# A change to a kernel

A Trainium2 kernel in raw Bass. Each change is traced through the code before it is run; then its result is given, and at the end why.

## The inputs

From the reference program:

~~~python
kernel_name = 'mk_conv_seq_d2_conv_nchw64_4b49e2'
~~~

The reference program's inputs, by name, type and shape:

~~~text
x: float32 [8, 64, 128, 128]
L0_conv_Wq: float32 [64, 64]
L0_conv_bq: float32 [64]
L0_conv_Wk: float32 [64, 64]
L0_conv_bk: float32 [64]
L0_conv_dw0: float32 [64, 1, 5, 1]
L0_conv_bdw0: float32 [64]
L0_conv_pw0: float32 [64, 64]
L0_conv_bpw0: float32 [64]
L0_conv_g0: float32 [64]
L0_conv_be0: float32 [64]
L0_conv_dw1: float32 [64, 1, 1, 5]
L0_conv_bdw1: float32 [64]
L0_conv_pw1: float32 [64, 64]
L0_conv_bpw1: float32 [64]
L0_conv_g1: float32 [64]
L0_conv_be1: float32 [64]
L0_conv_Wh: float32 [64, 128]
L0_conv_bh: float32 [64]
L0_conv_Wo: float32 [64, 64]
L0_conv_bo: float32 [64]
L0_conv_Wp: float32 [64, 64]
L0_conv_bp: float32 [64]
L0_conv_gn: float32 [64]
L0_conv_bn_: float32 [64]
L1_conv_in_proj_w: float32 [256, 64]
L1_conv_conv_w: float32 [128, 4]
L1_conv_conv_b: float32 [128]
L1_conv_x_proj_w: float32 [36, 128]
L1_conv_dt_proj_w: float32 [128, 4]
L1_conv_dt_proj_b: float32 [128]
L1_conv_A_log: float32 [128, 16]
L1_conv_D: float32 [128]
L1_conv_out_proj_w: float32 [64, 128]
L1_conv_proj_w: float32 [64, 64]
L1_conv_proj_b: float32 [64]
L1_conv_ln_g: float32 [64]
L1_conv_ln_b: float32 [64]
~~~

## The kernel

This version passes the check below. Parts that the changes do not touch are left out, as marked.

~~~python
import math
from contextlib import ExitStack
import numpy as np
import concourse.bass as bass
from concourse import mybir
F32 = mybir.dt.float32
BF16 = mybir.dt.bfloat16
ALU = mybir.AluOpType
ACT = mybir.ActivationFunctionType
AX = mybir.AxisListType
LN_EXP = "natural_log_exp_and_others"
P = 128
B, C, H, W = 8, 64, 128, 128
HP, WP = H // 2, W // 2
N = HP * WP
# ... lines 16 to 22 stand in the diff
TAPS = 4
EPS = 1e-5
INV_STD = float(1.0 / np.sqrt(1.0 + 1e-5))
TILES = B * H * W // TB
TPI = TILES // B
PAIRS = TPI // 2
# ... lines 29 to 35 stand in the diff
    ("bpw0", 64, 1), ("g1", 64, 1), ("be1", 64, 1), ("bpw1", 64, 1), ("bo", 128, 64),
    ("gn", 128, 64), ("bn", 128, 64), ("gavg", 64, 64), ("eps", 128, 1),
# ... lines 38 to 45 left out
    _o += _c
NCOL = _o
# ... lines 48 to 54 stand in the diff
        def psum(name):
            return ctx.enter_context(nc.psum_tensor(name, [P, TB], F32))
        def sem(name):
            return ctx.enter_context(nc.semaphore(name))
# ... lines 59 to 64 stand in the diff
        xb = sb("xb", [P, PADH * WP])
# ... lines 66 to 82 stand in the diff
        rden = sb("rden", [P, 4])
# ... lines 84 to 92 left out
        gapf = sb("gapf", [P, 1])
        dwq = sb("dwq", [P, 5])
        woq = sb("woq", [64, 2 * C - 1])
        bov = sb("bov", [P, 2 * C - 1])
        gq = sb("gq", [64, C - 1])
        sbr = sb("sbr", [64, 2])
        pws = sb("pws", [64, 2, 64])
# ... lines 100 to 117 stand in the diff
        pooled = [sem(f"pooled{i}") for i in range(2)]
        tap_v = sem("tap_v")
        tap_x = sem("tap_x")
        tap_h = sem("tap_h")
        setup_v = sem("setup_v")
        setup_p = sem("setup_p")
# ... lines 124 to 133 stand in the diff
        v_mm = sem("v_mm")
# ... lines 135 to 149 stand in the diff
        o_done = sem("o_done")
        zt_mm = sem("zt_mm")
        z_step = sem("z_step")
        var_done = sem("var_done")
        ln_step = sem("ln_step")
# ... lines 155 to 157 left out
        def queries(p, ch, lo=0, hi=P):
            return qlast[p][lo:hi, :] if ch == NQ - 1 else qf[lo:hi, ch * TB:ch * TB + TB]
        block = ctx.enter_context(nc.Block())
# ... lines 161 to 172 stand in the diff
                        for h in range(2):
                            sp.dma_start(xin[s][64 * h:64 * h + 64, :, :].rearrange("p h w -> p (h w)"),
                                         x[b, :, bass.ds((c2 * 2 + s) * 2048, 2048)]).then_inc(x_in[s], 16)
            def store_zn(b, chunks):
                for j in chunks:
                    s = j % 2
                    sp.wait_ge(zn_ready[s], b * (NQ // 2) + j // 2 + 1)
# ... lines 180 to 190 stand in the diff
            for s in range(2):
                sp.wait_ge(zn_out[s], 16 * B * NQ // 2)
            sp.wait_ge(pads_out, 16 * (1 + TAIL // 64))
        @block.gpsimd
        def _(pool):
            pool.memset(zeros[:, :], 0.0).then_inc(zeroed, 1)
            pool.memset(xb[:, :], 0.0).then_inc(zeroed, 1)
# ... lines 198 to 209 stand in the diff
                        pool.wait_ge(x_in[s], (b * 4 + c2 + 1) * 32)
                        pool.wait_ge(pooled[1 - s], (b * 4 + c2 + s) * 2)
                        pool.tensor_tensor(rowsum[:, :, :], xin[s][:, 0:16:2, :], xin[s][:, 1:16:2, :],
                                           ALU.add).then_inc(rows_added, 1)
                        pool.wait_ge(rows_added, (b * 4 + c2) * 2 + s + 1)
                        pool.tensor_tensor(xv[:, bass.ds(2 + c * 8, 8), :], rowsum[0:64, :, 0:W:2],
# ... lines 216 to 221 stand in the diff
                pool.wait_ge(ph_mm, b * NQ)
                pool.wait_ge(setup_v, 4)
# ... lines 224 to 243 stand in the diff
                dve.tensor_scalar(sbr[:, i:i + 1], w(f"g{i}"), INV_STD, None, ALU.mult).then_inc(setup_v, 1)
            dve.wait_ge(setup_v, 4)
# ... lines 246 to 252 left out
            dve.tensor_scalar(bqq[:, 0:1], st[1][:, 0:1], w("bh"), C ** -0.5, ALU.add, ALU.mult).then_inc(setup_v, 1)
            dve.tensor_copy(bov[:, 0:C], w("bo")).then_inc(setup_v, 1)
            dve.wait_ge(setup_p, 3)
# ... lines 256 to 286 stand in the diff
                dve.wait_ge(z_step, g * 9 + 1)
                for qb in range(4):
                    vq = vv[p][:, j * 4 + qb, 0:C]
                    dve.scalar_tensor_tensor(z[:, qb, :], zt[:, qb, 0:C], rden[:, qb:qb + 1], vq,
                                             ALU.mult, ALU.add).then_inc(z_step, 1)
                for qb in range(4):
                    dve.wait_ge(z_step, g * 9 + 2 + qb)
                    dve.bn_stats(stats[:, qb, :], z[:, qb, :]).then_inc(z_step, 1)
                dve.wait_ge(z_step, g * 9 + 9)
# ... lines 296 to 301 stand in the diff
                    dve.tensor_scalar(zn1[:, qb, :], z[:, qb, :], mv[:, qb, 0:1], rstd[:, qb:qb + 1],
                                      ALU.subtract, ALU.mult).then_inc(ln_step, 1)
                dve.wait_ge(ln_step, g * 5 + 4)
# ... lines 305 to 310 left out
            def mean(b):
                for s in range(2):
                    dve.wait_ge(pooled[s], (b + 1) * 8)
                dve.wait_ge(tg_ready, b * 2 * NQ)
                dve.tensor_reduce(gsum[0:64, :], xv[:, 2:2 + HP, :], AX.XY, ALU.add).then_inc(gap_v, 1)
                dve.wait_ge(gap_v, b * 3 + 1)
# ... lines 317 to 398 stand in the diff
                act.copy(osb[:, :], ob[:, :]).then_inc(o_done, 1)
            def rstds(g):
                act.wait_ge(var_done, g * 4 + 4)
# ... lines 402 to 477 stand in the diff
            mm.then_inc(setup_p, 1)
            for i in range(2):
                mm = pe.matmul(st[1][:, 0:1], w(f"whT{i}"), tbr[:, i, 0:1], start=(i == 0), stop=(i == 1))
            mm.then_inc(setup_p, 1)
# ... lines 482 to 535 stand in the diff
                        for half in range(2):
# ... lines 537 to 587 stand in the diff
LAG = 3
# ... lines 589 to 595 left out
def mamba_phase(nc, zn, crow, small, sel, up, out):
    with ExitStack() as ctx:
        def sb(name, shape, dt=F32):
            return ctx.enter_context(nc.sbuf_tensor(name, shape, dt))
        def psum(name):
            return ctx.enter_context(nc.psum_tensor(name, [P, TB], F32))
        def sem(name):
            return ctx.enter_context(nc.semaphore(name))
        skip = AT["gavg"][0] - P
        wt = sb("m_small", [P, NCOL - skip])
        def w(name):
            o, r, c = AT[name]
            return wt[0:r, 0:P] if name == "ident" else wt[0:r, o - skip:o - skip + c]
# ... lines 609 to 654 left out
        small_in = sem("m_small_in")
        pe_passed = sem("m_pe_passed")
        pool_passed = sem("m_pool_passed")
# ... lines 658 to 669 left out
        v_mm = sem("m_v_mm")
# ... lines 671 to 831 left out
            dve.tensor_scalar(neg[:, :], w("ident")[0:64, 0:64], -1.0, None, ALU.mult).then_inc(ini_v, 1)
            dve.tensor_scalar(dskip[:, :], w("ident"), w("Dv"), None, ALU.mult).then_inc(ini_v, 1)
# ... lines 834 to 1025 left out
        def _(pe):
# ... lines 1027 to 1117 left out
            with pe.Fori(0, B) as b:
                with pe.Fori(0, PAIRS) as i:
                    for s in range(2):
# ... lines 1121 to 1124 left out
                        for n in range(K):
# ... lines 1126 to 1135 stand in the diff
    lo = np.floor(pos).astype(np.int32)
    hi = np.minimum(lo + 1, HP - 1)
    f = pos - lo.astype(np.float32)
# ... lines 1139 to 1149 left out
def constants():
    m = upsampling()
    colw = np.concatenate([m.T, m.T], 0)
    up = np.zeros((TPI + 4, P, 4, P), np.float32)
    for t in range(TPI + 4):
        for r, first in enumerate((-1, 0, 0, 1)):
            for half in range(2):
                row = 2 * (t % TPI) + first + half
                if 0 <= row < HP:
                    rows = slice(64 * half, 64 * half + 64)
                    up[t, rows, r] = m[4 * (t % TPI) + r, row] * colw[rows]
    sel = np.zeros((96, S, P), np.float32)
    for part in range(3):
# ... lines 1163 to 1171 stand in the diff
    from concourse.bass_utils import run_bass_kernel_spmd as _run
    a = {n: np.asarray(v) for n, v in inputs.items()}
    l0 = lambda n: a["L0_conv_" + n]
    l1 = lambda n: a["L1_conv_" + n]
# ... lines 1176 to 1182 stand in the diff
    wp_x[63, 0:64] = l0("bp")
    wp_x[63, 64] = 1
    tap = l1("conv_w")
    taps = lambda i, j: np.concatenate([np.broadcast_to(tap[:, i], (64, P)), np.broadcast_to(tap[:, j], (64, P))], 0)
# ... lines 1187 to 1193 stand in the diff
        "dw": np.concatenate([l0("dw0").reshape(64, 5), l0("dw1").reshape(64, 5)], 0),
        "bdw": col(np.concatenate([l0("bdw0"), l0("bdw1")])),
        "bq": twice(col(l0("bq"))), "bk": twice(col(l0("bk"))), "bh": twice(col(l0("bh"))),
# ... lines 1197 to 1204 left out
    small = np.zeros((P, NCOL), np.float32)
    for name, (o, r, c) in AT.items():
# ... lines 1207 to 1213 stand in the diff
    program(nc, *args, out)
    r = _run(nc, [arrays], core_ids=[0])
    return r.results[0]["out"].reshape(B, C, H, W)
~~~

## The check

Each version is built for the chip and then run in the instruction-level simulator with its race detector on. The run must end, and the outputs must be finite and agree with the reference within bounds. A version can fail by a data race, a semaphore race, a deadlock, NaN or inf, wrong values, a read of memory that it has not written, or a refusal by the build. The simulator fills memory that was never written with NaN and refuses most reads of bytes that still belong to an earlier tile.

## Change 1, to the kernel above

~~~diff
--- before.py
+++ after.py
@@ -16,7 +16,12 @@
 TB = 512
 NQ = N // TB
 KT = N // P
-MAX_ROW_T = 20
+S1_PER_PAIR = 3
+S1_FIRST = 8
+ROWS_AT = 12
+ROW_T = 28
+RSTD_T = 20
+ZT_BLOCK = 8
 PADH = HP + 4
 D = 128
 S = 16
@@ -29,7 +34,7 @@
 HEAD = 64
 TAIL = 576
 LAYOUT = [
-    ("ident", 128, 128), ("wqT", 64, 128), ("wkT", 64, 128), ("woT", 64, 64), ("wo", 64, 64), ("wp", 64, 64), ("basis", 64, 63), ("boK", 64, 128),
+    ("ident", 128, 128), ("wqk", 128, 128), ("woT", 64, 64), ("wo", 64, 64), ("wp", 64, 64), ("basis", 64, 63), ("boK", 64, 128),
     ("wpX", 128, 65),
     ("pw0", 64, 64), ("pw1", 64, 64), ("whT0", 64, 128), ("whT1", 64, 128), ("dw", 128, 5),
     ("bdw", 128, 1), ("bq", 128, 1), ("bk", 128, 1), ("bh", 128, 1), ("g0", 64, 1), ("be0", 64, 1),
@@ -48,7 +53,7 @@
 def operand(tile, name):
     o, r, c = AT[name]
     return tile[0:r, o:o + c]
-def attention_phase(nc, x, small, sel, zn):
+def attention_phase(nc, x, small, rows, zn):
     with ExitStack() as ctx:
         def sb(name, shape, dt=F32):
             return ctx.enter_context(nc.sbuf_tensor(name, shape, dt))
@@ -59,6 +64,7 @@
         last = AT["inT"][0]
         wt = sb("a_small", [P, last])
         w = lambda name: operand(wt, name)
+        erow = sb("erow", [P, P], BF16)
         zeros = sb("a_zeros", [P, C])
         xin = [sb(f"xin{i}", [P, 16, W]) for i in range(2)]
         rowsum = sb("rowsum", [P, 8, W])
@@ -66,17 +72,18 @@
         xv = xb[0:64, :].rearrange("p (h w) -> p h w", w=WP)
         xh = xb[64:128, :].rearrange("p (h w) -> p h w", w=WP + 4)
         yc = sb("yc", [P, N])
-        yg = sb("yg", [P, N])
+        yx = sb("yx", [P, TB])
         kt = [sb(f"kt{i}", [P, N]) for i in range(2)]
         qf = sb("qf", [P, N - TB])
         qlast = [sb(f"qlast{i}", [P, TB]) for i in range(2)]
-        ka = sb("ka", [P, N], BF16)
+        ka = [sb(f"ka{i}", [P, N], BF16) for i in range(2)]
         qh = sb("qh", [P, N], BF16)
         qm = sb("qm", [P, N], BF16)
         vv = [sb(f"vv{i}", [P, KT, 2 * C]) for i in range(2)]
         sg = [sb(f"sg{i}", [P, TB]) for i in range(2)]
         kb = sb("kb", [P, TB])
         prob = [sb(f"prob{i}", [P, TB]) for i in range(4)]
+        mneg = [sb(f"mneg{i}", [P, TB], BF16) for i in range(2)]
         mpart = sb("mpart", [P, 32])
         mq = sb("mq", [P, 4])
         osb = sb("osb", [P, TB])
@@ -100,18 +107,16 @@
         tbr = sb("tbr", [64, 2, 2])
         wc = sb("wc", [P, P])
         bqq = sb("bqq", [P, 2])
-        st = [psum(f"st{i}") for i in range(2)]
+        st = [psum(f"st{i}") for i in range(4)]
         s1 = [psum(f"s1{i}") for i in range(2)]
         ob = psum("ob")
-        rb = psum("rb")
-        zb = psum("zb")
-        vb = psum("vb")
-        zt = zb[:, 0:4 * (C + 1)].rearrange("p (q c) -> p q c", c=C + 1)
+        mb = psum("mb")
+        zt = mb[:, 0:4 * (C + 1)].rearrange("p (q c) -> p q c", c=C + 1)
         small_in = sem("a_small_in")
         pads_out = sem("pads_out")
         pe_passed = sem("a_pe_passed")
+        pool_passed = sem("a_pool_passed")
         dve_passed = sem("a_dve_passed")
-        pool_passed = sem("a_pool_passed")
         zeroed = sem("zeroed")
         x_in = [sem(f"x_in{i}") for i in range(2)]
         rows_added = sem("rows_added")
@@ -124,10 +129,9 @@
         setup_a = sem("setup_a")
         gap_v = sem("gap_v")
         tg_ready = sem("tg_ready")
-        q_mm = sem("q_mm")
-        k_mm = sem("k_mm")
+        qk_mm = sem("qk_mm")
         sig_done = sem("sig_done")
-        kb_done = [sem(f"kb_done{i}") for i in range(2)]
+        kb_done = sem("kb_done")
         kf_done = sem("kf_done")
         kh_done = sem("kh_done")
         ka_done = sem("ka_done")
@@ -135,15 +139,15 @@
         v_done = sem("v_done")
         gelu_done = sem("gelu_done")
         ph_mm = sem("ph_mm")
-        qf_done = [sem(f"qf_done{i}") for i in range(2)]
+        qf_done = sem("qf_done")
         qh_done = sem("qh_done")
         qm_done = sem("qm_done")
-        krow = sem("krow")
         s1_mm = sem("s1_mm")
         s1_max = sem("s1_max")
         mq_done = sem("mq_done")
         mrow_mm = sem("mrow_mm")
-        mrow_done = sem("mrow_done")
+        mh_done = sem("mh_done")
+        mneg_done = sem("mneg_done")
         st_mm = sem("st_mm")
         exp_done = sem("exp_done")
         pv_mm = sem("pv_mm")
@@ -161,12 +165,13 @@
         @block.sync
         def _(sp):
             sp.dma_start(wt[:, :], small[:, 0:last]).then_inc(small_in, 16)
+            sp.dma_start(erow[:, :], rows).then_inc(small_in, 16)
             sp.wait_ge(zeroed, 4)
             sp.dma_start(zn[0:HEAD, :], zeros[0:HEAD, :]).then_inc(pads_out, 16)
             for i in range(TAIL // 64):
                 o = HEAD + B * N + 64 * i
                 sp.dma_start(zn[o:o + 64, :], zeros[0:64, :]).then_inc(pads_out, 16)
-            def load_x(b, first):
+            def load_x(b):
                 with sp.Fori(0, 4) as c2:
                     for s in range(2):
                         sp.wait_ge(pooled[s], (b * 4 + c2) * 2)
@@ -180,11 +185,11 @@
                     dst = zn[bass.ds(HEAD + b * N + j * TB, TB), :]
                     sp.dma_start(dst.rearrange("(q p) c -> p q c", p=P),
                                  znb[s][:, :, :]).then_inc(zn_out[s], 16)
-            load_x(0, True)
-            load_x(1, False)
+            load_x(0)
+            load_x(1)
             with sp.Fori(0, B - 2) as b:
                 store_zn(b, range(NQ - 2))
-                load_x(b + 2, False)
+                load_x(b + 2)
                 store_zn(b, range(NQ - 2, NQ))
             for b in (B - 2, B - 1):
                 store_zn(b, range(NQ))
@@ -198,12 +203,7 @@
             for i in range(2):
                 pool.memset(vv[i][:, :, 2 * C - 1:2 * C], 1.0).then_inc(zeroed, 1)
             pool.wait_ge(zeroed, 4)
-            with pool.Fori(0, B) as b:
-                pool.wait_ge(tap_h, b * 5 * NQ)
-                pool.wait_ge(v_mm, b * NQ)
-                pool.wait_ge(tg_ready, b * 2 * NQ)
-                pool.wait_ge(tap_v, b * NQ * 5)
-                pool.sem_inc(pool_passed, 1)
+            def pooling(b):
                 with pool.Fori(0, 4) as c2:
                     for s in range(2):
                         c = c2 * 2 + s
@@ -216,6 +216,7 @@
                                            rowsum[0:64, :, 1:W:2], ALU.add).then_inc(pooled[s], 1)
                         pool.tensor_tensor(xh[:, bass.ds(c * 8, 8), 2:2 + WP], rowsum[64:128, :, 0:W:2],
                                            rowsum[64:128, :, 1:W:2], ALU.add).then_inc(pooled[s], 1)
+            def horizontal(b):
                 pool.wait_ge(pooled[0], (b + 1) * 8)
                 pool.wait_ge(pooled[1], (b + 1) * 8)
                 pool.wait_ge(gelu_done, b * NQ)
@@ -224,20 +225,44 @@
                 for ch in range(NQ):
                     part = slice(ch * TB, ch * TB + TB)
                     yh = yc[64:128, part].rearrange("p (h w) -> p h w", w=WP)
-                    yx = yg[64:128, part].rearrange("p (h w) -> p h w", w=WP)
+                    tx = yx[64:128, :].rearrange("p (h w) -> p h w", w=WP)
                     for k in range(5):
                         tap = dwq[64:128, k:k + 1].unsqueeze(2).broadcast_to([64, 8, WP])
-                        to = yh if k == 0 else yx
-                        if k >= 2:
+                        to = yh if k == 0 else tx
+                        if k >= 1:
                             pool.wait_ge(tap_h, (b * NQ + ch) * 5 + k)
                         pool.tensor_tensor(to, xh[:, ch * 8:ch * 8 + 8, k:k + WP], tap, ALU.mult)\
                             .then_inc(tap_h if k == 0 else tap_x, 1)
                         if k > 0:
                             pool.wait_ge(tap_x, (b * NQ + ch) * 4 + k)
                             pool.tensor_tensor(yh, yh, to, ALU.add).then_inc(tap_h, 1)
+            def rests(b, p):
+                for ch in range(NQ):
+                    cols = slice(ch * TB, ch * TB + TB)
+                    pool.wait_ge(qh_done, b * NQ + ch + 1)
+                    pool.wait_ge(ka_done, b * NQ + ch)
+                    pool.wait_ge(tap_h, (b + 1) * 5 * NQ)
+                    pool.sem_inc(pool_passed, 1)
+                    pool.tensor_tensor(qm[:, cols], queries(p, ch), qh[:, cols], ALU.subtract).then_inc(qm_done, 1)
+                    pool.wait_ge(kh_done, b * NQ + ch + 1)
+                    pool.wait_ge(qm_done, b * NQ + ch + 1)
+                    pool.tensor_tensor(ka[p][64:128, cols], kt[p][64:128, cols], ka[p][64:128, cols],
+                                       ALU.subtract).then_inc(ka_done, 1)
+            with pool.Fori(0, B // 2) as b2:
+                for p in range(2):
+                    b = b2 * 2 + p
+                    pool.wait_ge(tap_h, b * 5 * NQ)
+                    pool.wait_ge(v_mm, b * NQ)
+                    pool.wait_ge(tg_ready, b * 2 * NQ)
+                    pool.wait_ge(tap_v, b * NQ * 5)
+                    pool.wait_ge(ka_done, b * NQ)
+                    pool.sem_inc(pool_passed, 1)
+                    pooling(b)
+                    horizontal(b)
+                    rests(b, p)
         @block.vector
         def _(dve):
-            dve.wait_ge(small_in, 16)
+            dve.wait_ge(small_in, 32)
             dve.tensor_scalar(dwq[:, :], w("dw"), 0.25, None, ALU.mult).then_inc(setup_v, 1)
             dve.tensor_scalar(woq[:, 0:C], w("woT"), 0.25, None, ALU.mult).then_inc(setup_v, 1)
             for i in range(2):
@@ -256,31 +281,34 @@
             dve.tensor_copy(gq[:, :], s1[0][0:64, 0:C - 1]).then_inc(setup_v, 1)
             dve.wait_ge(setup_p, 5)
             dve.tensor_scalar(woq[:, C:2 * C - 1], s1[1][0:64, 0:C - 1], 0.25, None, ALU.mult).then_inc(setup_v, 1)
-            dve.tensor_copy(bov[:, C:2 * C - 1], vb[:, 0:C - 1]).then_inc(setup_v, 1)
-            def vertical(b, ch):
+            dve.tensor_copy(bov[:, C:2 * C - 1], mb[:, 0:C - 1]).then_inc(setup_v, 1)
+            def tap(b, ch, k):
                 yv = yc[0:64, bass.ds(ch * TB, TB)].rearrange("p (h w) -> p h w", w=WP)
-                for k in range(5):
-                    rows = xv[:, bass.ds(ch * 8 + k, 8), :]
-                    if k == 0:
-                        dve.wait_ge(gelu_done, b * NQ)
-                        dve.tensor_scalar(yv, rows, dwq[0:64, 0:1], None, ALU.mult).then_inc(tap_v, 1)
-                    else:
-                        dve.wait_ge(tap_v, (b * NQ + ch) * 5 + k)
-                        dve.scalar_tensor_tensor(yv, rows, dwq[0:64, k:k + 1], yv, ALU.mult,
-                                                 ALU.add).then_inc(tap_v, 1)
-            def maxima(g):
-                for t in range(32):
-                    dve.wait_ge(s1_mm, g * 32 + t + 1)
-                    dve.tensor_reduce(mpart[:, t:t + 1], s1[t % 2][:, :], AX.X, ALU.max).then_inc(s1_max, 1)
-                    if t % 8 == 7:
-                        qb = t // 8
-                        dve.wait_ge(s1_max, g * 32 + t + 1)
-                        if t == 7:
-                            dve.wait_ge(mrow_mm, g)
-                        dve.tensor_reduce(mq[:, qb:qb + 1], mpart[:, t - 7:t + 1], AX.X,
-                                          ALU.max).then_inc(mq_done, 1)
-            def normalise(b, p, j):
-                j2, s = j // 2, j % 2
+                rows_k = xv[:, bass.ds(ch * 8 + k, 8), :]
+                if k == 0:
+                    dve.wait_ge(ph_mm, b * NQ)
+                    dve.tensor_scalar(yv, rows_k, dwq[0:64, 0:1], None, ALU.mult).then_inc(tap_v, 1)
+                else:
+                    dve.wait_ge(tap_v, (b * NQ + ch) * 5 + k)
+                    dve.scalar_tensor_tensor(yv, rows_k, dwq[0:64, k:k + 1], yv, ALU.mult,
+                                             ALU.add).then_inc(tap_v, 1)
+            def maximum(g, t):
+                dve.wait_ge(s1_mm, g * 32 + t + 1)
+                dve.tensor_reduce(mpart[:, t:t + 1], s1[t % 2][:, :], AX.X, ALU.max).then_inc(s1_max, 1)
+                if t % 8 == 7:
+                    qb = t // 8
+                    dve.wait_ge(s1_max, g * 32 + t + 1)
+                    if t == 7:
+                        dve.wait_ge(mrow_mm, g)
+                    dve.tensor_reduce(mq[:, qb:qb + 1], mpart[:, t - 7:t + 1], AX.X,
+                                      ALU.max).then_inc(mq_done, 1)
+            def shift_row(g, par):
+                dve.wait_ge(mh_done, g + 1)
+                for lo in (32, 96):
+                    dve.scalar_tensor_tensor(mneg[par][lo:lo + 32, :], mb[lo:lo + 32, :], -1.0,
+                                             mneg[par][lo:lo + 32, :], ALU.mult,
+                                             ALU.subtract).then_inc(mneg_done, 1)
+            def quotients(b, p, j):
                 g = b * NQ + j
                 dve.wait_ge(zt_mm, g + 1)
                 dve.reciprocal(rden[:, :], zt[:, :, C]).then_inc(z_step, 1)
@@ -296,6 +324,9 @@
                 dve.sem_inc(dve_passed, 1)
                 for qb in range(4):
                     dve.bn_aggr(mv[:, qb, :], stats[:, qb, :]).then_inc(var_done, 1)
+            def normalise(b, j):
+                j2, s = j // 2, j % 2
+                g = b * NQ + j
                 dve.wait_ge(rstd_done, g + 1)
                 dve.wait_ge(var_done, g * 4 + 4)
                 for qb in range(4):
@@ -317,82 +348,79 @@
                 for half in range(2):
                     dve.tensor_scalar(gapf[64 * half:64 * half + 64, :], gsum[0:64, :], 1.0 / (16 * N), None,
                                       ALU.mult).then_inc(gap_v, 1)
-            def keys_queries(b, p):
-                kf = kt[p]
+            def keys_values(b, p, behind):
+                if behind is not None:
+                    for t in range(S1_FIRST):
+                        maximum(behind, t)
                 for ch in range(NQ):
                     g = b * NQ + ch
                     cols = slice(ch * TB, ch * TB + TB)
                     dve.wait_ge(sig_done, g + 1)
-                    dve.wait_ge(k_mm, g + 1)
+                    dve.wait_ge(qk_mm, g * 2 + 2)
                     dve.wait_ge(kf_done, g)
-                    dve.scalar_tensor_tensor(kb[:, :], s1[ch % 2][:, :], w("bk"), sg[ch % 2][:, :], ALU.add,
-                                             ALU.mult).then_inc(kb_done[ch % 2], 1)
-                    dve.wait_ge(kb_done[ch % 2], b * (NQ // 2) + ch // 2 + 1)
-                    dve.tensor_tensor(kf[:, cols], kb[:, :], kf[:, cols], ALU.add).then_inc(kf_done, 1)
+                    dve.scalar_tensor_tensor(kb[:, :], st[2 * (ch % 2) + 1][:, :], w("bk"), sg[ch % 2][:, :],
+                                             ALU.add, ALU.mult).then_inc(kb_done, 1)
+                    dve.wait_ge(kb_done, g + 1)
+                    dve.tensor_tensor(kt[p][:, cols], kb[:, :], kt[p][:, cols], ALU.add).then_inc(kf_done, 1)
                     dve.wait_ge(v_mm, g + 1)
                     dve.tensor_tensor(vv[p][:, ch * 4:ch * 4 + 4, 0:2 * C - 1],
-                                      vb[:, 0:4 * (2 * C - 1)].rearrange("p (t c) -> p t c", c=2 * C - 1),
+                                      mb[:, 0:4 * (2 * C - 1)].rearrange("p (t c) -> p t c", c=2 * C - 1),
                                       bov[:, :].unsqueeze(1).broadcast_to([P, 4, 2 * C - 1]), ALU.add)\
                        .then_inc(v_done, 1)
-                    if ch > 0:
-                        middle(g - 1, p, ch - 1)
-                        query_rest(b, p, ch - 1)
-                middle(b * NQ + NQ - 1, p, NQ - 1)
-                dve.wait_ge(ka_done, (b + 1) * NQ)
-                dve.memset(kf[64:65, :], 1.0).then_inc(krow, 1)
-                query_rest(b, p, NQ - 1)
-            def query_rest(b, p, ch):
-                cols = slice(ch * TB, ch * TB + TB)
-                dve.wait_ge(qh_done, b * NQ + ch + 1)
-                dve.tensor_tensor(qm[:, cols], queries(p, ch), qh[:, cols], ALU.subtract).then_inc(qm_done, 1)
-            def batch(b, p, first, more):
-                maxima(b * NQ + 1)
-                if not first:
-                    normalise(b - 1, 1 - p, NQ - 1)
-                taps = {1: (0, 1), 2: (2, 3), 3: (4, 5), 4: (6,), 5: (7,)}
-                for j in range(NQ - 2):
-                    maxima(b * NQ + j + 2)
-                    normalise(b, p, j)
-                    if more and j == 0:
-                        mean(b + 1)
-                    if more:
-                        for ch in taps.get(j, ()):
-                            vertical(b + 1, ch)
-                if more:
-                    keys_queries(b + 1, 1 - p)
-                    maxima(b * NQ + NQ)
-                normalise(b, p, NQ - 2)
-            def middle(g, p, ch):
-                cols = slice(ch * TB, ch * TB + TB)
-                dve.wait_ge(kh_done, g + 1)
-                dve.tensor_tensor(ka[64:128, cols], kt[p][64:128, cols], ka[64:128, cols],
-                                  ALU.subtract).then_inc(ka_done, 1)
+                    if behind is not None:
+                        for t in range(S1_FIRST + 3 * ch, S1_FIRST + 3 * ch + 3):
+                            maximum(behind, t)
+            def chunk(b, p, j, first, more):
+                g = b * NQ + j
+                before = not (first and j == 0)
+                pb, pp, pj = (b, p, j - 1) if j > 0 else (b - 1, 1 - p, NQ - 1)
+                deferred = more and j == NQ - 2
+                if deferred or (not more and j == NQ - 1):
+                    quotients(pb, pp, pj)
+                    if deferred:
+                        for ch in TAPS_AT.get(j, ()):
+                            for k in range(5):
+                                tap(b + 1, ch, k)
+                    normalise(pb, pj)
+                    if deferred:
+                        keys_values(b + 1, 1 - p, g + 1)
+                        shift_row(g + 1, (j + 1) % 2)
+                    return
+                todo = [(ch, k) for ch in TAPS_AT.get(j, ()) for k in range(5)] if more else []
+                for t in range(32):
+                    maximum(g + 1, t)
+                    if t == ZT_BLOCK and before:
+                        quotients(pb, pp, pj)
+                    if t > ZT_BLOCK and t % 2 == 0 and todo:
+                        tap(b + 1, *todo.pop(0))
+                if before:
+                    normalise(pb, pj)
+                shift_row(g + 1, (j + 1) % 2)
+                if more and j == 1:
+                    mean(b + 1)
+            def image(b, p, first, more):
+                for j in range(NQ):
+                    chunk(b, p, j, first, more)
             mean(0)
             with dve.Fori(0, NQ) as ch:
-                vertical(0, ch)
-            keys_queries(0, 0)
-            maxima(0)
-            batch(0, 0, True, True)
+                for k in range(5):
+                    tap(0, ch, k)
+            keys_values(0, 0, None)
+            for t in range(32):
+                maximum(0, t)
+            shift_row(0, 0)
+            image(0, 0, True, True)
             with dve.Fori(0, (B - 2) // 2) as b2:
                 for s in range(2):
-                    batch(b2 * 2 + s + 1, 1 - s, False, True)
-            batch(B - 1, 1, False, False)
-            normalise(B - 1, 1, NQ - 1)
+                    image(b2 * 2 + s + 1, 1 - s, False, True)
+            image(B - 1, 1, False, False)
+            quotients(B - 1, 1, NQ - 1)
+            normalise(B - 1, NQ - 1)
         @block.scalar
         def _(act):
-            def exps(g, next_row, rest, at=MAX_ROW_T):
-                for t in range(KT):
-                    if t == at and next_row is not None:
-                        max_row(g + 1, next_row)
-                    if t == KT - 6 and rest:
-                        rstds(g - 1)
-                    act.wait_ge(st_mm, g * KT + t + 1)
-                    if t >= 4:
-                        act.wait_ge(pv_mm, g * (KT // 2) + (t - 4) // 2 + 1)
-                    act.activation(prob[t % 4][:, :], st[t % 2][:, :], ACT.Exp).then_inc(exp_done, 1)
-            def max_row(g, row):
+            def shift(g, par):
                 act.wait_ge(mrow_mm, g + 1)
-                act.mul(row, rb[0:1, :], -1.0).then_inc(mrow_done, 1)
+                act.mul(mneg[par][:, :], mb[:, :], -1.0).then_inc(mh_done, 1)
             def outputs(g):
                 act.wait_ge(pv_mm, (g + 1) * (KT // 2))
                 act.wait_ge(zt_mm, g)
@@ -402,76 +430,77 @@
                 act.activation(lnv[:, :], mv[:, :, 1], ACT.Ln, bias=w("eps")).then_inc(setup_a, 1)
                 act.wait_ge(setup_a, g + 1)
                 act.activation(rstd[:, :], lnv[:, :], ACT.Exp, scale=-0.5).then_inc(rstd_done, 1)
-            def keys(b, p, ch):
-                g = b * NQ + ch
-                act.wait_ge(q_mm, g + 1)
-                act.wait_ge(kb_done[ch % 2], b * (NQ // 2) + ch // 2)
-                act.activation(sg[ch % 2][:, :], st[ch % 2][:, :], ACT.Sigmoid, bias=w("bq")).then_inc(sig_done, 1)
-                if ch > 0:
-                    round_keys(b, p, ch - 1)
+            def scaled(p, ch, half):
+                cols, rows_c, tops = slice(ch * TB, ch * TB + TB), slice(ch * 8, ch * 8 + 8), slice(ch * 8 + 2, ch * 8 + 10)
+                lo = 64 * half
+                src = xv[:, tops, :] if half == 0 else xh[:, rows_c, 2:2 + WP]
+                act.activation(kt[p][lo:lo + 64, cols].rearrange("p (h w) -> p h w", w=WP), src, ACT.Copy,
+                               scale=gapf[lo:lo + 64, :]).then_inc(tg_ready, 1)
             def round_keys(b, p, ch):
                 act.wait_ge(kf_done, b * NQ + ch + 1)
-                act.copy(ka[:, ch * TB:ch * TB + TB], kt[p][:, ch * TB:ch * TB + TB]).then_inc(kh_done, 1)
-            def scaled(p, ch):
-                cols, rows, tops = bass.ds(ch * TB, TB), bass.ds(ch * 8, 8), bass.ds(ch * 8 + 2, 8)
-                act.activation(kt[p][0:64, cols].rearrange("p (h w) -> p h w", w=WP), xv[:, tops, :], ACT.Copy,
-                               scale=gapf[0:64, :]).then_inc(tg_ready, 1)
-                act.activation(kt[p][64:128, cols].rearrange("p (h w) -> p h w", w=WP), xh[:, rows, 2:2 + WP],
-                               ACT.Copy, scale=gapf[64:128, :]).then_inc(tg_ready, 1)
+                act.copy(ka[p][:, ch * TB:ch * TB + TB], kt[p][:, ch * TB:ch * TB + TB]).then_inc(kh_done, 1)
             def keys_queries(b, p):
                 act.wait_ge(tap_v, (b + 1) * NQ * 5)
                 act.wait_ge(tap_h, (b + 1) * 5 * NQ)
                 act.wait_ge(setup_v, 14)
+                for half in range(4):
+                    cols = slice(half * 2 * TB, half * 2 * TB + 2 * TB)
+                    act.activation(yc[:, cols], yc[:, cols], ACT.Gelu, bias=w("bdw")).then_inc(gelu_done, 2)
                 for ch in range(NQ):
+                    g = b * NQ + ch
+                    act.wait_ge(qk_mm, g * 2 + 1)
+                    act.wait_ge(kb_done, g - 1) if ch > 0 else act.wait_ge(kb_done, g)
+                    act.activation(sg[ch % 2][:, :], st[2 * (ch % 2)][:, :], ACT.Sigmoid, bias=w("bq"))\
+                       .then_inc(sig_done, 1)
+                    if ch > 0:
+                        round_keys(b, p, ch - 1)
                     cols = slice(ch * TB, ch * TB + TB)
-                    act.activation(yg[:, cols], yc[:, cols], ACT.Gelu, bias=w("bdw")).then_inc(gelu_done, 1)
-                for ch in range(NQ):
-                    keys(b, p, ch)
-                    cols = slice(ch * TB, ch * TB + TB)
-                    act.wait_ge(ph_mm, b * NQ + ch + 1)
-                    act.activation(queries(p, ch), ob[:, :], ACT.Identity, bias=bqq[:, 0:1])\
-                       .then_inc(qf_done[ch % 2], 1)
-                    act.wait_ge(qf_done[ch % 2], b * (NQ // 2) + ch // 2 + 1)
+                    act.wait_ge(ph_mm, g + 1)
+                    act.activation(queries(p, ch), ob[:, :], ACT.Identity, bias=bqq[:, 0:1]).then_inc(qf_done, 1)
+                    act.wait_ge(qf_done, g + 1)
                     act.copy(qh[:, cols], queries(p, ch)).then_inc(qh_done, 1)
                 round_keys(b, p, NQ - 1)
                 act.preload_act_table_set(LN_EXP)
-            def batch(b, p, first, more):
-                g = b * NQ
-                exps(g, qf[64:65, TB:2 * TB], not first)
+            def chunk(b, p, j, first, more):
+                g = b * NQ + j
+                deferred = more and j == NQ - 2
+                if more and j == 2:
+                    act.wait_ge(gap_v, (b + 1) * 3 + 3)
+                for t in range(KT):
+                    if t == RSTD_T and not (first and j == 0):
+                        rstds(g - 1)
+                    if t == ROW_T and not deferred and (more or j < NQ - 1):
+                        shift(g + 1, (j + 1) % 2)
+                    if more and 2 <= j < NQ - 2 and t in (8, 12, 16, 22):
+                        n = (8, 12, 16, 22).index(t)
+                        scaled(1 - p, 2 * (j - 2) + n // 2, n % 2)
+                    act.wait_ge(st_mm, g * KT + t + 1)
+                    if t >= 4:
+                        act.wait_ge(pv_mm, g * (KT // 2) + (t - 4) // 2 + 1)
+                    act.activation(prob[t % 4][:, :], st[t % 4][:, :], ACT.Exp).then_inc(exp_done, 1)
                 outputs(g)
-                exps(g + 1, qf[64:65, 2 * TB:3 * TB], True)
-                outputs(g + 1)
-                if more:
-                    act.wait_ge(gap_v, (b + 1) * 3 + 3)
-                with act.Fori(2, NQ - 2) as j:
-                    exps(b * NQ + j, qf[64:65, bass.ds((j + 1) * TB, TB)], True)
-                    outputs(b * NQ + j)
-                    if more:
-                        for half in range(2):
-                            scaled(1 - p, j * 2 + (half - 4))
-                exps(g + NQ - 2, qlast[p][64:65, :], True)
-                outputs(g + NQ - 2)
-                if more:
+                if deferred:
                     keys_queries(b + 1, 1 - p)
-                    act.wait_ge(qm_done, (b + 2) * NQ)
-                exps(g + NQ - 1, qf[64:65, 0:TB] if more else None, True)
-                outputs(g + NQ - 1)
-            act.wait_ge(small_in, 16)
+                    shift(g + 1, (j + 1) % 2)
+            def image(b, p, first, more):
+                for j in range(NQ):
+                    chunk(b, p, j, first, more)
+            act.wait_ge(small_in, 32)
             act.wait_ge(gap_v, 3)
             for ch in range(NQ):
-                scaled(0, ch)
+                for half in range(2):
+                    scaled(0, ch, half)
             keys_queries(0, 0)
-            act.wait_ge(qm_done, NQ)
-            max_row(0, qf[64:65, 0:TB])
-            batch(0, 0, True, True)
+            shift(0, 0)
+            image(0, 0, True, True)
             with act.Fori(0, (B - 2) // 2) as b2:
                 for s in range(2):
-                    batch(b2 * 2 + s + 1, 1 - s, False, True)
-            batch(B - 1, 1, False, False)
+                    image(b2 * 2 + s + 1, 1 - s, False, True)
+            image(B - 1, 1, False, False)
             rstds(B * NQ - 1)
         @block.tensor
         def _(pe):
-            pe.wait_ge(small_in, 16)
+            pe.wait_ge(small_in, 32)
             pe.wait_ge(setup_v, 8)
             for i in range(2):
                 mm = pe.matmul(st[0][64 * i:64 * i + 64, 0:P], pws[:, i, :], w(f"whT{i}"), start=True, stop=True)
@@ -482,54 +511,112 @@
             pe.matmul(s1[0][0:64, 0:C - 1], w("wp"), w("basis"), start=True, stop=True).then_inc(setup_p, 1)
             pe.wait_ge(setup_v, 12)
             pe.matmul(s1[1][0:64, 0:C - 1], w("wo"), gq[:, :], start=True, stop=True).then_inc(setup_p, 1)
-            pe.matmul(vb[:, 0:C - 1], w("boK"), gq[:, :], start=True, stop=True).then_inc(setup_p, 1)
+            pe.matmul(mb[:, 0:C - 1], w("boK"), gq[:, :], start=True, stop=True).then_inc(setup_p, 1)
             pe.wait_ge(setup_v, 14)
-            def score_block(t, q0):
+            def score_block(g, p, j, t):
+                pe.wait_ge(s1_max, g * 32 + t - 1) if t >= 2 else pe.wait_ge(s1_max, g * 32)
                 qb, kc = t // 8, t % 8
-                q = bass.ds(q0 + qb * P, P)
-                keys = ka[:, kc * TB:kc * TB + TB]
+                q = slice(j * TB + qb * P, j * TB + qb * P + P)
+                keys = ka[p][:, kc * TB:kc * TB + TB]
                 pe.matmul(s1[t % 2][:, :], qh[:, q], keys, start=True, stop=False)
                 pe.matmul(s1[t % 2][:, :], qm[:, q], keys, start=False, stop=True).then_inc(s1_mm, 1)
-            def maxima_blocks(g, q0, t):
-                pe.wait_ge(s1_max, g * 32 + t - 1) if t >= 2 else pe.wait_ge(s1_max, g * 32)
-                score_block(t, q0)
             def max_rows(g):
                 pe.wait_ge(mq_done, g * 4 + 4)
-                pe.wait_ge(mrow_done, g)
+                pe.wait_ge(z_step, (g - 1) * 9) if not isinstance(g, int) else \
+                    pe.wait_ge(z_step, max(g - 1, 0) * 9)
+                pe.wait_ge(mneg_done, g * 2)
                 for qb in range(4):
-                    mm = pe.matmul(rb[0:1, qb * P:qb * P + P], mq[:, qb:qb + 1], w("ident"),
+                    mm = pe.matmul(mb[:, qb * P:qb * P + P], mq[:, qb:qb + 1].broadcast_to([P, P]), w("ident"),
                                    start=True, stop=True)
                 mm.then_inc(mrow_mm, 1)
             def project(g):
                 pe.wait_ge(o_done, g + 1)
-                pe.wait_ge(ln_step, g * 5)
+                pe.wait_ge(mneg_done, g * 2 + 4)
                 for qb in range(4):
                     mm = pe.matmul(zt[:, qb, :], osb[:, qb * P:qb * P + P], w("wpX"), start=True, stop=True)
                 mm.then_inc(zt_mm, 1)
-            def chunk(g, p, q, ahead, behind, fresh=None):
-                pe.wait_ge(mrow_done, g + 1)
-                if fresh is not None:
-                    pe.wait_ge(sig_done, fresh * NQ + NQ)
-                for t in range(KT + 2):
-                    if t < KT:
-                        if t >= 2:
-                            pe.wait_ge(exp_done, g * KT + t - 1)
-                        pe.matmul(st[t % 2][:, :], kt[p][0:C + 1, t * P:t * P + P], q,
-                                  start=True, stop=True).then_inc(st_mm, 1)
-                    if fresh is not None and t == 1:
-                        pe.wait_ge(qm_done, fresh * NQ + NQ)
-                        pe.wait_ge(krow, fresh + 1)
-                        pe.wait_ge(v_done, fresh * NQ + NQ)
-                    first = 0 if fresh is None else 2
-                    if ahead is not None and first <= t < KT // 2 + first:
-                        for u in (2 * (t - first), 2 * (t - first) + 1):
-                            maxima_blocks(g + 1, ahead, u)
-                    if ahead is not None and t == MAX_ROW_T - 2:
+            def keys_queries(b, p, behind, pq):
+                if behind is not None:
+                    for t in range(S1_FIRST):
+                        score_block(behind, pq, NQ - 1, t)
+                for ch in range(NQ):
+                    g = b * NQ + ch
+                    cols = slice(ch * TB, ch * TB + TB)
+                    pe.wait_ge(tg_ready, g * 2 + 2)
+                    pe.wait_ge(kb_done, g - 1 if ch > 0 else g)
+                    if ch < 2 and behind is not None:
+                        pe.wait_ge(exp_done, behind * KT)
+                    pe.sem_inc(pe_passed, 1)
+                    for half in range(2):
+                        lo = 64 * half
+                        pe.matmul(st[2 * (ch % 2) + half][:, :], w("wqk")[lo:lo + 64, :], kt[p][lo:lo + 64, cols],
+                                  start=True, stop=True).then_inc(qk_mm, 1)
+                    if behind is not None:
+                        for t in range(S1_FIRST + 3 * ch, S1_FIRST + 3 * ch + 3):
+                            score_block(behind, pq, NQ - 1, t)
+                    pe.wait_ge(v_done, g)
+                    if ch == 0 and behind is not None:
+                        pe.wait_ge(z_step, (behind - 1) * 9)
+                    pe.sem_inc(pe_passed, 1)
+                    for t in range(4):
+                        o = 2 * WP + (ch * 4 + t) * P
+                        mm = pe.matmul(mb[:, t * (2 * C - 1):(t + 1) * (2 * C - 1)], xb[0:64, o:o + P], woq[:, :],
+                                       start=True, stop=True)
+                    mm.then_inc(v_mm, 1)
+                    pe.wait_ge(gelu_done, g + 1)
+                    if ch == 0:
+                        if behind is not None:
+                            pe.wait_ge(o_done, behind)
+                    else:
+                        pe.wait_ge(qf_done, g)
+                    pe.matmul(ob[:, :], wc[:, :], yc[:, ch * TB:ch * TB + TB], start=True,
+                              stop=True).then_inc(ph_mm, 1)
+                if behind is not None:
+                    pe.wait_ge(v_done, b * NQ + NQ)
+                    max_rows(behind)
+            def chunk(b, p, j, first, more):
+                g = b * NQ + j
+                par = j % 2
+                deferred = more and j == NQ - 2
+                fresh = more and j == NQ - 1
+                ahead = not deferred and (more or j < NQ - 1)
+                blocks = 0
+                pe.wait_ge(mneg_done, g * 2 + 2)
+                if fresh or (first and j == 0):
+                    pe.wait_ge(qf_done, (b + 1 if fresh else b) * NQ + NQ)
+                    pe.wait_ge(kb_done, (b + 1 if fresh else b) * NQ + NQ)
+                    pe.wait_ge(kf_done, (b + 1 if fresh else b) * NQ + NQ)
+                    pe.wait_ge(v_done, (b + 1 if fresh else b) * NQ + NQ)
+                for i in range(KT // 2 + 1):
+                    if i < KT // 2:
+                        if i >= 2:
+                            pe.wait_ge(exp_done, g * KT + 2 * i - 2)
+                        elif not (first and j == 0):
+                            pe.wait_ge(exp_done, g * KT + 2 * i - 2)
+                        pe.sem_inc(pe_passed, 1)
+                        banks = [st[(2 * i + half) % 4] for half in range(2)]
+                        for half in range(2):
+                            lo = 64 * half
+                            pe.matmul(banks[half][:, :], erow[lo:lo + 64, :], mneg[par][lo:lo + 64, :],
+                                      start=True, stop=False)
+                        for half in range(2):
+                            lo, t = 64 * half, 2 * i + half
+                            pe.matmul(banks[half][:, :], kt[p][lo:lo + 64, t * P:t * P + P],
+                                      queries(p, j, lo, lo + 64), start=False, stop=True).then_inc(st_mm, 1)
+                    if ahead:
+                        if fresh and i == 1:
+                            pe.wait_ge(qm_done, (b + 2) * NQ)
+                            pe.wait_ge(ka_done, (b + 2) * NQ)
+                        if not (fresh and i == 0):
+                            for _ in range(min(S1_PER_PAIR, 32 - blocks)):
+                                score_block(g + 1, 1 - p if fresh else p, 0 if fresh else j + 1, blocks)
+                                blocks += 1
+                    if i == 1 and not (first and j == 0):
+                        project(g - 1)
+                    if ahead and i == ROWS_AT:
                         max_rows(g + 1)
-                    if behind and t == 3:
-                        project(g - 1)
-                    if t >= 3 and t % 2 == 1:
-                        k = t - 3
+                    if i >= 1:
+                        k = 2 * (i - 1)
                         if k == 0:
                             pe.wait_ge(o_done, g)
                         pe.wait_ge(exp_done, g * KT + k + 2)
@@ -537,51 +624,25 @@
                             mm = pe.matmul(ob[64 * half:64 * half + 64, :], vv[p][:, k + half, C:2 * C],
                                            prob[(k + half) % 4][:, :], start=(k == 0), stop=(k == KT - 2))
                         mm.then_inc(pv_mm, 1)
-            def keys_queries(b, p, behind):
-                for ch in range(NQ):
-                    g = b * NQ + ch
-                    cols = slice(ch * TB, ch * TB + TB)
-                    pe.wait_ge(tg_ready, (b * NQ + ch + 1) * 2)
-                    pe.wait_ge(kb_done[ch % 2], b * (NQ // 2) + ch // 2)
-                    pe.sem_inc(pe_passed, 1)
-                    pe.matmul(st[ch % 2][:, :], w("wqT"), kt[p][0:64, cols], start=True, stop=True).then_inc(q_mm, 1)
-                    pe.matmul(s1[ch % 2][:, :], w("wkT"), kt[p][0:64, cols], start=True, stop=True).then_inc(k_mm, 1)
-                    pe.wait_ge(v_done, g)
-                    pe.sem_inc(pe_passed, 1)
-                    for t in range(4):
-                        o = 2 * WP + (ch * 4 + t) * P
-                        mm = pe.matmul(vb[:, t * (2 * C - 1):(t + 1) * (2 * C - 1)], xb[0:64, o:o + P], woq[:, :],
-                                       start=True, stop=True)
-                    mm.then_inc(v_mm, 1)
-                    pe.wait_ge(gelu_done, b * NQ + ch + 1)
-                    if ch == 0:
-                        if behind:
-                            pe.wait_ge(o_done, b * NQ - 1)
-                    else:
-                        pe.wait_ge(qf_done[(ch - 1) % 2], b * (NQ // 2) + (ch - 1) // 2 + 1)
-                    pe.matmul(ob[:, :], wc[:, :], yg[:, ch * TB:ch * TB + TB], start=True,
-                              stop=True).then_inc(ph_mm, 1)
-            def batch(b, p, first, more):
-                g = b * NQ
-                chunk(g, p, qf[0:C + 1, 0:TB], TB, not first)
-                with pe.Fori(1, NQ - 1) as j:
-                    chunk(b * NQ + j, p, qf[0:C + 1, bass.ds(j * TB, TB)], j * TB + TB, True)
-                if more:
-                    keys_queries(b + 1, 1 - p, True)
-                chunk(g + NQ - 1, p, qlast[p][0:C + 1, :], 0 if more else None, True, b + 1 if more else None)
-            keys_queries(0, 0, False)
+                if deferred:
+                    keys_queries(b + 1, 1 - p, g + 1, p)
+            def image(b, p, first, more):
+                for j in range(NQ):
+                    chunk(b, p, j, first, more)
+            keys_queries(0, 0, None, None)
             pe.wait_ge(qm_done, NQ)
-            pe.wait_ge(krow, 1)
+            pe.wait_ge(ka_done, NQ)
+            for t in range(32):
+                score_block(0, 0, 0, t)
             pe.wait_ge(v_done, NQ)
-            for t in range(32):
-                maxima_blocks(0, 0, t)
             max_rows(0)
-            batch(0, 0, True, True)
+            image(0, 0, True, True)
             with pe.Fori(0, (B - 2) // 2) as b2:
                 for s in range(2):
-                    batch(b2 * 2 + s + 1, 1 - s, False, True)
-            batch(B - 1, 1, False, False)
+                    image(b2 * 2 + s + 1, 1 - s, False, True)
+            image(B - 1, 1, False, False)
             project(B * NQ - 1)
+TAPS_AT = {2: (0, 1), 3: (2, 3), 4: (4, 5), 5: (6,), 6: (7,)}
 K = 13
 LEAD = 4
 AHEAD = 3
@@ -1126,10 +1187,10 @@
                             step(n, g + 1, 1 - s, False)
                             prep(n, g + 2, s, b * PAIRS + i + 2)
                             post(n, g)
-def program(nc, x, small, sel, up, out):
+def program(nc, x, small, sel, up, rows, out):
     zn = nc.dram_tensor("zn_tokens", (HEAD + B * N + TAIL, C), F32, kind="Internal").ap()
     crow = nc.dram_tensor("c_rows", (2, (S + NB) * TB), F32, kind="Internal").ap()
-    attention_phase(nc, x, small, sel, zn)
+    attention_phase(nc, x, small, rows, zn)
     mamba_phase(nc, zn, crow, small, sel, up, out)
 def upsampling():
     pos = np.arange(2 * HP, dtype=np.float32) * np.float32((HP - 1) / (2 * HP - 1))
@@ -1163,9 +1224,11 @@
         for n in range(S):
             sel[32 * part + n, n, :] = 1
     eye = np.eye(P, dtype=np.float32)
+    rows = np.zeros((P, P), np.float32)
+    rows[0::32] = 1
     return {"ident": eye,
             "gavg": np.full((64, 64), 1 / 64, np.float32), "cent": eye[:64, :64] - np.float32(1 / 64),
-            "eps": np.full((P, 1), EPS, np.float32)}, sel.reshape(96, -1), up.reshape(-1, 4 * P)
+            "eps": np.full((P, 1), EPS, np.float32)}, sel.reshape(96, -1), up.reshape(-1, 4 * P), rows
 def kernel(**inputs):
     import ml_dtypes
     import concourse.bacc as _bacc
@@ -1176,7 +1239,7 @@
     col = lambda v: v.reshape(-1, 1)
     twice = lambda v: np.concatenate([v, v], 0)
     over = lambda v: np.broadcast_to(v.reshape(1, -1), (P, v.size))
-    ops, sel, up = constants()
+    ops, sel, up, rows = constants()
     basis = centred_basis()
     wp_x = np.zeros((64, 65), np.float32)
     wp_x[0:63, 0:64] = basis.T
@@ -1187,7 +1250,7 @@
     xp = l1("x_proj_w")
     gap = np.zeros((P, 16), np.float32)
     ops.update({
-        "wqT": np.concatenate([l0("Wq").T] * 2, 1), "wkT": np.concatenate([l0("Wk").T] * 2, 1),
+        "wqk": np.concatenate([np.concatenate([l0("Wq").T] * 2, 1), np.concatenate([l0("Wk").T] * 2, 1)], 0),
         "woT": l0("Wo").T, "wo": l0("Wo"), "wp": l0("Wp"), "basis": basis,
         "boK": np.broadcast_to(col(l0("bo")), (64, P)), "wpX": twice(wp_x), "pw0": l0("pw0"), "pw1": l0("pw1"),
         "whT0": np.concatenate([l0("Wh")[:, :64].T] * 2, 1), "whT1": np.concatenate([l0("Wh")[:, 64:].T] * 2, 1),
@@ -1207,7 +1270,7 @@
         small[0:r, o:o + c] = ops[name]
     nc = _bacc.Bacc("TRN2", target_bir_lowering=False, num_devices=1)
     arrays = {"x": np.ascontiguousarray(a["x"]).reshape(B, C, H * W), "small": small,
-              "sel": sel.astype(ml_dtypes.bfloat16), "up": up}
+              "sel": sel.astype(ml_dtypes.bfloat16), "up": up, "rows": rows.astype(ml_dtypes.bfloat16)}
     args = [nc.dram_tensor(n, v.shape, mybir.dt.from_np(v.dtype), kind="ExternalInput").ap()
             for n, v in arrays.items()]
     out = nc.dram_tensor("out", (B, C, H * W), F32, kind="ExternalOutput").ap()
~~~

### Trace

1. Hunks in order.
- Constants: `S1_PER_PAIR=3`, `S1_FIRST=8`, `ROWS_AT=12`, `ROW_T=28`, `RSTD_T=20`, `ZT_BLOCK=8`.
- LAYOUT: `wqk` [128,128] replaces `wqT` and `wkT`.
- SBUF: adds `erow`, `yx`, a second `ka`, and `mneg` x2; drops `yg`.
- PSUM: `st` x4, `s1` x2, `ob`, and `mb` (in place of `rb`, `zb`, `vb`).
- Semaphores: `qk_mm`, single `kb_done` and `qf_done`, `mh_done`, `mneg_done`; `krow` and `mrow_done` go.
- SP: one more load on `small_in`.
- Pool: `pooling`, `horizontal` and the new `rests` (writes `qm`, `ka`).
- DVE: split `tap`, `maximum`, `shift_row`, `quotients`, `normalise`, `keys_values`, `chunk`.
- ACT: `shift`, in-place Gelu on `yc`, four `st` banks.
- PE: `score_block` with its own wait, `max_rows` and `project` on `mb`, interleaved `keys_queries`, row-paired chunks.
- Host: `rows` array and the `wqk` data.

2. Space and banks. 4+2+1+1 = 8 banks of 2 KiB, exactly PSUM's eight. SBUF per partition: -16 KiB (`yg`), +2 (`yx`), +8 (`ka`), +2 (`mneg`), +0.25 (`erow`), -0.5 (layout), so it shrinks. `erow` is loaded by DMA from a bf16 array, and PE waits `small_in` 32. No refusal here.

3. New arithmetic of the shift. `max_rows` uses `mq[:, qb:qb + 1].broadcast_to([P, P])` against `ident`, so every row of `mb` holds the maxima. ACT writes bf16(-m) to all of `mneg`. DVE rows 32.. and 96.. become -m minus the rounded part. `rows[0::32] = 1` makes each half of `erow` select one high row and one low row: 0 and 32, or 64 and 96. The sum is -m. The DVE op has one PSUM input (`mb`) and one SBUF input, which is within the Trainium skill's limit of one PSUM tensor input (page "PSUM — Partial Sum Buffer"). Values are right.

4. Is `mneg` or `mb` reused too early? `shift(1,1)` writes `mneg[1]` during chunk 0 and `shift(2,0)` writes `mneg[0]` in chunk 1, after ACT has waited `st_mm` for all of chunk 0. `max_rows(g+1)` waits `z_step` g*9, which is `quotients(g-1)` complete, and `mneg_done` 2g+2, which is the previous shift complete. `project(g-1)` waits 2g+2 as well. `mb` is ordered.

5. Banks in chunk 0. Pair i=0 uses st0/st1 and i=1 uses st2/st3. The earlier sigmoid and key reads are closed by `kb_done` at NQ. For i=2, `exp_done >= g*KT + 2` frees st0/st1. The two row halves write different banks, so no two row tiles share one. Chunk 1, i=0 waits `g*KT - 2`, i.e. t=28 and 29 of the previous chunk, which are the last users of st0/st1. Closed.

6. First image setup, `keys_queries(0, 0, None, None)` against `keys_values(0, 0, None)`. With ch=0, PE issues the qk pair (`qk_mm` 2) and then the v matmuls (`v_mm` 1) with no score blocks. DVE waits `sig_done` 1, `qk_mm` 2, `v_mm` 1. ACT's Gelu adds 2 per half-pair, so `gelu_done` reaches 8 = NQ. Pool's `rests` needs `qh_done` and `kh_done`, both from ACT. This part proceeds.

7. A normal chunk, g=0. PE puts 3 blocks in each i, so 32 blocks are issued by i=10, and `max_rows(1)` comes at i=12. ACT stops before t=28 for `mrow_mm` 2, which PE can supply because i=12 and below need only `exp_done` up to 24. DVE at t=8 in later chunks takes `quotients(g-1)`, after `project(g-1)` at i=1. `project` needs `o_done` g from `outputs(g-1)`, already issued. `rstds` at t=20 follows. Taps at j=2: ten taps, and even t from 10 to 30 gives eleven slots. No cycle in chunks 0 to 5.

8. Chunk 6 of image 0 (`deferred`, g=6). PE finishes the chunk and calls `keys_queries(1, 1, 7, 0)`, so behind=7. DVE, after `quotients(…,5)`, the taps of ch 7 and `normalise`, calls `keys_values(1, 1, 7)`. Do the two interleave in a matching order?
 PE: blocks 0..7, then for ch=0 the qk pair, then `for t in range(S1_FIRST + 3 * ch, ...)`, i.e. blocks 8, 9, 10, and only then the v matmuls with `v_mm`.
 DVE: maxima 0..7, then for ch=0 `sig_done`, `qk_mm`, the key ops, then `dve.wait_ge(v_mm, g + 1)`, the `vv` add, and only then maxima 8, 9, 10.

9. With numbers. `score_block` waits `s1_max >= g*32 + t - 1`, with g=7.
 - Block 8 waits 224+7 = 231: seven maxima of this chunk; DVE supplies eight, so it passes.
 - Block 9 waits 232: eight maxima, passes.
 - Block 10 waits 233: nine maxima, so maximum t=8 must be done.
 DVE's `s1_max` stands at 224+8 = 232. Its next increment comes from maximum(7, 8), placed behind `dve.wait_ge(v_mm, 9)` (b=1, ch=0, g=8). `v_mm` stands at 8 from image 0. Its ninth increment is on PE, behind block 10. Each engine waits on the other.

10. Can anything else release either? `s1_max` is incremented only in `maximum` on DVE; `v_mm` only in PE's `keys_queries`. Both streams execute in order, and the semaphore wait on PE blocks what follows it. DVE's earlier waits in ch=0 are reachable: ACT runs its Gelus, then the sigmoid after `qk_mm`. So DVE certainly arrives at the `v_mm` wait. The two-deep `s1` buffer permits blocks 8 and 9 ahead, not a third. The cycle is certain on every schedule.

11. The tail, separately. `project(B * NQ - 1)` has g=63 and waits `mneg_done` 63*2+4 = 130. `shift_row` is called once at start, 8 times in each of images 0..6, and 7 times in image 7: 64 calls, two increments each, 128 in total. This wait also could never be met.

12. Could a race precede chunk 6? `yx` is reused under `tap_h` waits for k>=1; `qm` in `rests` follows `qh_done`; the in-place `yc` is protected by `ph_mm` in `tap(…,0)` and in Pool's `horizontal`. `scaled(1-p)` writes `kt[1]` in chunks 2..5 of image 0, with no earlier reader. `xb` for image 1 is refilled only after `tap_v`, `tap_h`, `v_mm`, `tg_ready` of image 0. None found.

13. Weighing. The build side and the first six chunks appear sound. The first fault met is the cross wait of step 9, in image 0's deferred chunk, with the unreachable 130 of step 11 behind it. Both are hangs, and both are certain. The forecast is a deadlock between PE's block 10 and DVE's wait on `v_mm`.

Verdict before the run: it deadlocks (chance of passing: 2 in 100).

### Result

The version deadlocked.

~~~text
DeadlockException: Deadlock detected!
simulate(): machine quiescent with 15 timeline(s) still parked — deadlock:
  Core 0: PE waits for DVE, DVE waits for PE.
  The program has branches, so an instruction said to be still to come may never run.
  Core 0: PE is stuck at I-14434 (Matmult, kernel.py:521): s1_max (Sem133) is 232 and must be >= 233. DVE I-2254 (TensorReduce, kernel.py:297) would add 1, but comes 1 instruction after I-2252, where DVE is stuck; 791 more instructions would add to it.
  Core 0: DVE is stuck at I-2252 (TensorTensor, kernel.py
~~~

## Trying a fix

Steps 8 to 10 found it: PE at I-14434 is block 10, needing `s1_max` 233 against 232; DVE's I-2252, whose line is cut, is the `vv` add behind `v_mm`. Maxima go before that wait. Step 11's 130 against 128 is mended too.

~~~diff
--- before.py
+++ after.py
@@ -363,4 +363,7 @@
                     dve.wait_ge(kb_done, g + 1)
                     dve.tensor_tensor(kt[p][:, cols], kb[:, :], kt[p][:, cols], ALU.add).then_inc(kf_done, 1)
+                    if behind is not None:
+                        for t in range(S1_FIRST + 3 * ch, S1_FIRST + 3 * ch + 3):
+                            maximum(behind, t)
                     dve.wait_ge(v_mm, g + 1)
                     dve.tensor_tensor(vv[p][:, ch * 4:ch * 4 + 4, 0:2 * C - 1],
@@ -368,7 +371,4 @@
                                       bov[:, :].unsqueeze(1).broadcast_to([P, 4, 2 * C - 1]), ALU.add)\
                        .then_inc(v_done, 1)
-                    if behind is not None:
-                        for t in range(S1_FIRST + 3 * ch, S1_FIRST + 3 * ch + 3):
-                            maximum(behind, t)
             def chunk(b, p, j, first, more):
                 g = b * NQ + j
@@ -532,5 +532,5 @@
             def project(g):
                 pe.wait_ge(o_done, g + 1)
-                pe.wait_ge(mneg_done, g * 2 + 4)
+                pe.wait_ge(mneg_done, g * 2 + 2)
                 for qb in range(4):
                     mm = pe.matmul(zt[:, qb, :], osb[:, qb * P:qb * P + P], w("wpX"), start=True, stop=True)
~~~

DVE now serves maxima 8 to 10 before it needs `v_mm`, in PE's own order, for every `ch`. In `project`, 2g+2 reaches exactly 128 at g=63; inside a chunk, PE has already waited for the larger count at the chunk's start, so `mb` stays ordered. The last `project` follows `quotients(62)` through `var_done` and `o_done`. The main risk is a fault in later images that the hang hid. Chance of passing: 72 in 100.

The patched version passed the check.

The run confirms the pair: the check passed, though the patched version was not run on a chip. Neither hunk ran alone, so the run does not prove that the `mneg_done` hunk was needed. The patch cures the faults. In exchange, each `vv` add in a deferred chunk, and the `v_done` behind it, now follows three maxima. The wait for 2g+2 in `project` repeats one that PE has already passed.

## Why change 1 failed

The deciding rule comes from the code: two in-order streams hang when each waits on an increment that stands behind the other's wait and nothing else can supply it. Before the change, PE ran no score block inside `keys_queries`. The blocks in front of its `v_mm` increments needed only maxima that DVE ran before its own `keys_queries`, so none of those maxima stood behind DVE's wait for `v_mm`. A chip would hang too: the Trainium skill makes VectorE's queue strict FIFO and keeps TensorE's matmuls in program order (page "TensorE: Matmul & The Clock Gate").

The trace in hindsight. The verdict before the run was right. Steps 8 to 10 decided it: they set the two orders side by side, reached the numbers and closed the cycle.

Step 11's second fault also recounts: 1 + 7*8 + 7 = 64 calls of `shift_row`, 128 increments. The failing run stopped before it, and the patched version does not have it. Lowering that count loses no order, since `pe.wait_ge(mneg_done, g * 2 + 2)` at the start of chunk g already asks what `project(g - 1)` asked. For the last call, after chunk 63, `quotients(62)` is ordered through `var_done` and `o_done`.

Step 12 looked for races only before chunk 6. The patched version ran all images with no race reported, which agrees with it.

To carry over. When work on a shared buffer is interleaved into another loop on two engines, write both loop bodies side by side. For each wait, find the increment that meets it and the waits in front of that increment; none of them may need, directly or through another engine, something that stands behind the first wait. For a wait with a lookahead count, also compare its last call with the total increments.
